# A change to a kernel

A Trainium2 kernel in raw Bass. Each change is traced through the code before it is run; then its result is given, and at the end why.

## The inputs

The reference program's inputs, by name, type and shape:

~~~text
x: float32 [2, 2048, 512]
ctx_2048: float32 [2, 154, 1024]
L0_attn_Wqkv: float32 [512, 1536]
L0_attn_bqkv: float32 [1536]
L0_attn_Wproj: float32 [512, 512]
L0_attn_bproj: float32 [512]
L0_attn_mapping: int32 [2048]
L0_xattn_Wq: float32 [512, 1024]
L0_xattn_Wkv: float32 [1024, 2048]
L0_xattn_null_kv: float32 [2, 64]
L0_xattn_Wout: float32 [1024, 512]
L0_xattn_ln_scale: float32 [512]
L0_xattn_ln_bias: float32 [512]
L0_ffn_Wr: float32 [512, 8]
L0_ffn_br: float32 [8]
L0_ffn_W1: float32 [8, 512, 512]
L0_ffn_b1: float32 [8, 512]
L0_ffn_W2: float32 [8, 512, 512]
L0_ffn_b2: float32 [8, 512]
~~~

## The kernel

This version passes the check below. Parts that the changes do not touch are left out, as marked.

~~~python
import concourse.bass as bass
from concourse import mybir
from concourse.alu_op_type import AluOpType as ALU
from contextlib import ExitStack
F32 = mybir.dt.float32
F32R = mybir.dt.float32r
I32 = mybir.dt.int32
ACT = mybir.ActivationFunctionType
AX = mybir.AxisListType
P = 128
B, M, D = 2, 2048, 512
T = B * M
NT = T // P
# ... lines 14 to 16 left out
H1, D1, SEG, DIL, BLK = 16, 32, 128, 4, 64
NSEG = M // SEG
# ... lines 19 to 22 left out
H2, D2, CTX, LC = 16, 64, 1024, 154
KC = CTX // P
REM = LC - P
# ... lines 26 to 28 left out
INNER = H2 * D2
KI = INNER // P
SCALE2 = float(D2) ** -0.5
# ... lines 32 to 36 left out
E = 8
CAP = T // E
ROW = D + 4
NOBODY = 2 * T
def need(eng, sem, value):
    if not isinstance(value, int) or value > 0:
        eng.wait_ge(sem, value)
def hold(eng, sem, value):
    if not isinstance(value, int) or value > 0:
        eng.wait_ge(sem, value)
        eng.nop(nofuse=True)
def rest_row(h, k):
    return 2 * k + h if h < 2 else P // 2 + 2 * k + h - 2
# ... lines 50 to 54 left out
def decoder_kernel(nc, x, ctx, wqkv, bqkv, wproj, bproj, mapping, wq2, wkv2, null_kv, wout, ln_scale, ln_bias,
# ... lines 56 to 62 left out
    slots_dram = nc.dram_tensor("slot_rows", (2 * T, ROW), F32, kind="Internal").ap()
    slot_tiles = slots_dram.rearrange("(n p) d -> p n d", p=P)
    with ExitStack() as keep:
        def sb(name, shape, dt=F32, stack=keep):
            return stack.enter_context(nc.sbuf_tensor(name, shape, dt))
        taken = []
        def sem(name):
            taken.append(nc.alloc_semaphore(name=name))
            return taken[-1]
# ... lines 72 to 75 left out
        banks = keep.enter_context(nc.psum_tensor("bank", [P, 8, 512], F32))
        bank = [banks[:, n, :] for n in range(8)]
        ident = sb("ident", [P, P])
# ... lines 79 to 85 left out
        lns_b = sb("lns_b", [P, D])
        lnb_b = sb("lnb_b", [P, D])
        br_b = sb("br_b", [P, E])
        wr_sb = sb("wr_sb", [P, KD, E])
        k2 = sb("k2", [P, B, KI, L2])
        v2_main = sb("v2_main", [P, B, INNER])
        v2_rest = sb("v2_rest", [P, B, 4, 2 * D2])
# ... lines 93 to 96 left out
        def lay(name, shape, dt, over, skip=0):
            return nc.alloc_sbuf_tensor_at(name, shape, dt, offset=place[over] + skip)
# ... lines 99 to 101 left out
        turned_h, turned_l = shared("turned_h", [P, KD, G * P], F32R), shared("turned_l", [P, KD, G * P], F32R)
# ... lines 103 to 110 left out
        with stage_a:
# ... lines 112 to 117 left out
            bproj_b = sb("bproj_b", [P, D], F32, stage_a)
            bq_col = sb("bq_col", [P, KD], F32, stage_a)
            idx_all = sb("idx_all", [P, NT], I32, stage_a)
            head_pick = sb("head_pick", [P, 32], F32, stage_a)
            head_spread = sb("head_spread", [P, KD, P], F32, stage_a)
            seg_tab = sb("seg_tab", [1, T // BLK], I32, stage_a)
            with ExitStack() as st:
                setup(nc, sem, lambda *a: sb(*a, stack=st), bank, x_rows, ctx, wqkv, bqkv, wproj, bproj, mapping, wkv2,
# ... lines 126 to 130 left out
            with ExitStack() as st:
                self_attention(nc, sem, lambda *a: sb(*a, stack=st), banks, x_rows, x_tiles, x1_tiles, ident, head_mask,
# ... lines 133 to 136 left out
        with ExitStack() as st:
            cross_attention(nc, sem, lambda *a: sb(*a, stack=st), banks, x1_tiles, out_tiles, slots_dram, slot_tiles,
# ... lines 139 to 141 left out
        with ExitStack() as st:
            experts(nc, sem, lambda *a: sb(*a, stack=st), bank, slot_tiles, out_rows, w1, b1, w2, b2, ident,
                    big_h, big_l, tiles, turned_h, turned_l, wide, rows)
def setup(nc, sem, sb, bank, x_rows, ctx, wqkv, bqkv, wproj, bproj, mapping, wkv2, null_kv, ln_scale, ln_bias, wr, br,
          slot_tiles, ident, upper, ones, head_mask, minus_half, rev, token_int, token_f, bproj_b, lns_b, lnb_b, br_b,
          wr_sb, k2, v2_main, v2_rest, wq_h, wq_l, wp_h, wp_l, bq_col, k1, v1, idx_all, head_pick, head_spread,
          seg_tab, lay, tiles):
    CB = 256
    NC = 2 * INNER // CB
    KB, HB = NC // 2, CB // P
    raw = lay("raw", [P, 2, 2048], F32, "rows")
    wc_h = lay("wc_h", [P, 2, 8, CB], F32R, "wide")
    wc_l = lay("wc_l", [P, 2, 8, CB], F32R, "wide", 16384)
    ct_h = lay("ct_h", [P, KC, 3 * P], F32R, "big_h")
    ct_l = lay("ct_l", [P, KC, 3 * P], F32R, "big_l")
    xk = tiles[:, :, :]
    main = xk.rearrange("p (a b) d -> p a (b d)", a=2)
    ctx_rest = lay("ctx_rest", [P, CTX], F32, "big_h", 12288)
    ctx_sb = [main[:, 0, :], main[:, 1, :], ctx_rest[:, :]]
    xkt = [(wp_h[:, :, :], wp_l[:, :, :]),
           tuple(a[:, :, :].rearrange("p k t -> p (k t)")[:, 0:KD * 512].rearrange("p (k t) -> p k t", k=KD)
                 for a in (ct_h, ct_l))]
    v_tmp = lay("v_tmp", [P, 2, D], F32, "big_l", 12288)
    v_last = v_tmp[:, :, :].rearrange("p a d -> p (a d)")
# ... lines 166 to 190 stand in the diff
    units = []
    for n in range(NC):
        units.append((wkv2[:, n * CB:(n + 1) * CB], 8, wc_h[:, n % 2, :, :], wc_l[:, n % 2, :, :]))
    for part in range(2):
        units.append((wqkv[:, (part + 1) * D:(part + 2) * D], 4,
                      *(a[:, part, :, :].rearrange("p k n -> p (k n)").rearrange("p (k n) -> p k n", k=4)
                        for a in (wc_h, wc_l))))
    wkv_a = [(units[NC + part][2], units[NC + part][3]) for part in range(2)]
    units.append((wqkv[:, 0:D], 4, wq_h[:, :, :], wq_l[:, :, :]))
    units.append((wproj[:, :], 4, wp_h[:, :, :], wp_l[:, :, :]))
    NU = len(units)
# ... lines 202 to 207 stand in the diff
        def _(sp):
            def load(u):
                src, chunks, _, _ = units[u]
# ... lines 211 to 276 stand in the diff
                               pattern=[[-32, 4]], channel_multiplier=1).then_inc(masks, 1)
            pool.wait_ge(masks, 8)
            pool.affine_select(out=head_mask[:, :], in_=head_mask[:, :], compare_op=ALU.is_ge, fill=0.0, base=31,
                               pattern=[[32, 4]], channel_multiplier=-1).then_inc(masks, 1)
            pool.iota(token_int[:, :], pattern=[[P, NT]], base=0, channel_multiplier=1).then_inc(masks, 1)
            pool.memset(v_tmp[:, 0, :], 0.0).then_inc(masks, 1)
            pool.wait_ge(masks, 11)
# ... lines 284 to 290 stand in the diff
                    pool.indirect_dma_start(out=xk[:, n, :], out_offset=None, in_=x_rows,
                                            in_offset=bass.IndirectOffsetOnAxis(ap=kidx[:, b, n:n + 1], axis=0))\
                        .then_inc(xk_loaded, 16)
                pool.wait_ge(xk_eps, b + 1)
                pool.tensor_tensor(rstd[:, :], var_eps[:, :], minus_half[:, :], ALU.pow).then_inc(xk_rstd, 1)
        @block.scalar
# ... lines 297 to 319 stand in the diff
                for c in range(HB if n < KB else 3):
                    act.wait_ge(kv_done, m + 1)
                    src = bank[2 + m % 3]
                    if n < KB:
# ... lines 324 to 349 stand in the diff
                    act.activation(k1[:, c, b * NSEG:b * NSEG + NSEG, :],
                                   bank[2 + m % 3][:, :].rearrange("p (s k) -> p s k", s=NSEG), ACT.Identity,
                                   bias=bk_col[:, c:c + 1]).then_inc(kv_evac, 1)
                    m += 1
                    if b == 0:
                        turn(CR + 4 + c)
                for n in range(4):
                    i = 4 * b + n
                    act.wait_ge(v_biased, i + 1)
                    for s in range(4):
                        for c in (2, 3):
                            last = act.activation(v1[32 * c:32 * c + 32, b * NSEG + 4 * n + s, :],
                                                  v_tmp[32 * s:32 * s + 32, i % 2, c * P:(c + 1) * P], ACT.Copy)
                    last.then_inc(v_copied_act, 1)
                if b == 0:
                    split(NC + 2)
                    split(NC + 3)
# ... lines 367 to 391 stand in the diff
                    last = dve.bn_stats(stats[:, n, :], xk[:, n, :])
                last.then_inc(xk_stats, 1)
                dve.wait_ge(xk_stats, b + 1)
                for n in range(4):
                    last = dve.bn_aggr(mv[:, n, :], stats[:, n, :])
                last.then_inc(xk_aggr, 1)
                dve.wait_ge(xk_aggr, b + 1)
                dve.tensor_scalar(var_eps[:, :], mv[:, :, 1], EPS1, None, ALU.add).then_inc(xk_eps, 1)
                dve.wait_ge(xk_rstd, b + 1)
# ... lines 401 to 434 stand in the diff
                    for k in range(4):
                        turn(CR + k)
                if u == XB + 3:
# ... lines 438 to 444 stand in the diff
                    i = 4 * b + n
                    dve.wait_ge(v_done, i + 1)
                    need(dve, v_copied, i - 1)
                    need(dve, v_copied_act, i - 1)
                    dve.tensor_tensor(v_tmp[:, i % 2, :], bank[5 + i % 2][:, :], bv_b[:, :], ALU.add)\
                        .then_inc(v_biased, 1)
                    dve.wait_ge(v_biased, i + 1)
                    for s in range(4):
                        for c in (0, 1):
                            last = dve.tensor_copy(v1[32 * c:32 * c + 32, b * NSEG + 4 * n + s, :],
                                                   v_tmp[32 * s:32 * s + 32, i % 2, c * P:(c + 1) * P])
                    last.then_inc(v_copied, 1)
                if b == 0:
                    split(NC + 2)
# ... lines 459 to 495 stand in the diff
            for b in range(B):
                xkt_h, xkt_l = xkt[b]
# ... lines 498 to 504 stand in the diff
                                       k == KD - 1)
                    last.then_inc(kv_done, 1)
                    m += 1
                    if b == 0:
                        turn_keys(1, c)
# ... lines 510 to 515 stand in the diff
                        last = product(pe, bank[5 + i % 2][:, :], t,
                                       [a[:, k, :] for a in wkv_a[1]], k == 0, k == KD - 1)
                    last.then_inc(v_done, 1)
def self_attention(nc, sem, sb, banks, x_rows, x_tiles, x1_tiles, ident, head_mask, minus_half, bproj_b, wq_h, wq_l,
                   wp_h, wp_l, bq_col, k1, v1, idx_all, head_pick, head_spread, seg_tab, wq2, wout, lay, floor, early, k2, big_h,
                   big_l, tiles, turned_h, turned_l, wide):
    xg, xt_h, xt_l = tiles, turned_h, turned_l
    qt = wide[:, :, 0:KD, :]
    (neg_top, total2, recip2), both_prob, wo_h, wo_l = early
    first_prob = both_prob[:, 0, :, :]
    wo_raw = nc.alloc_sbuf_tensor_at("a_wo_raw", [P, KI, D], F32, offset=floor + 32768)
    w_raw = lay("a_w_raw", [P, KD, INNER], F32, "big_l")
    at_h = lay("a_at_h", [P, 2, KD, P], F32R, "wide", 24576)
    at_l = lay("a_at_l", [P, 2, KD, P], F32R, "wide", 28672)
    xr = lay("a_xr", [P, G, D], F32, "rows")
    prob = lay("a_prob", [P, 2, D], F32, "rows", 8192)
    recip_t, mixed = lay("a_recip_t", [P, D], F32, "rows", 12288), lay("a_mixed", [P, D], F32, "rows", 14336)
    k_seg = sb("a_k_seg", [P, 4, KD, NKEY])
    v_seg = sb("a_v_seg", [P, 4, KD * D1])
# ... lines 535 to 545 left out
    s = {n: sem("a_" + n) for n in names}
    gathered = [sem(f"a_gathered{k}") for k in range(G)]
    wo_loaded = [sem(f"a_wo_loaded{u}") for u in range(4)]
    next_loaded = [sem(f"a_next_loaded{k}") for k in range(G)]
    xr_loaded = [sem(f"a_xr_loaded{t}") for t in range(G)]
    x1_stored = [sem(f"a_x1_stored{t}") for t in range(G)]
# ... lines 552 to 560 left out
    def part(a, u):
# ... lines 562 to 567 left out
    block = nc.Block()
    with block as block:
        @block.sync
        def _(sp):
            def load(n):
                k = n % G
                need(sp, x1_stored[k], 16 * (n // G))
                sp.dma_start(xr[:, k, :], x_tiles[:, n, :]).then_inc(xr_loaded[k], 16)
# ... lines 576 to 605 left out
        def _(pool):
# ... lines 607 to 632 left out
            def step(i, t, n):
# ... lines 634 to 643 left out
                if tiled(n):
                    hold(pool, xr_loaded[t], 16 * (i + 1))
                    pool.tensor_tensor(xr[:, t, :], xr[:, t, :], bproj_b[:, :], ALU.add).then_inc(s["res_biased"], 1)
# ... lines 647 to 657 left out
        def _(act):
            def expo(n):
                act.wait_ge(s["s_shifted"], n + 1)
                act.activation(prob[:, n % 2, :], prob[:, n % 2, :], ACT.Exp, scale=SCALE1).then_inc(s["s_exp"], 1)
            def q_copy(i, c):
                act.wait_ge(s["q_done"], KD * i + c + 1)
                if i == NG:
                    act.activation(wide[:, 0, c, :], q_bank[c % 2][:, :], ACT.Copy).then_inc(s["q_evac"], 1)
# ... lines 666 to 672 left out
            def recip_copy(n):
                act.wait_ge(s["recip_spread"], n + 1)
                act.activation(recip_t[:, :], r_bank[:, :], ACT.Copy).then_inc(s["recip_evac"], 1)
            def at_copy(n):
                act.wait_ge(s["a_norm"], n + 1)
                act.activation(at_h[:, n % 2, :, :], columns(mixed[:, :]), ACT.Copy).then_inc(s["a_high"], 1)
            def split(n):
                if n == SPLIT_AT[0]:
                    act.wait_ge(s["w_loaded"], 16 * KD)
                act.activation(piece(big_h, n), piece(w_raw, n), ACT.Copy).then_inc(s["w_high"], 1)
# ... lines 683 to 691 left out
            def wo_split(u):
# ... lines 693 to 695 left out
                act.activation(part(wo_h, u), part(wo_raw, u), ACT.Copy).then_inc(s["wo_high"], 1)
# ... lines 697 to 734 left out
        def _(dve):
            def row_stats(m):
# ... lines 737 to 745 left out
                dve.tensor_scalar(var_eps[:, k:k + 1], mv[:, k, 1:2], EPS1, None, ALU.add).then_inc(s["eps_done"], 1)
# ... lines 747 to 751 left out
            def shift(n):
# ... lines 753 to 757 left out
                dve.tensor_tensor(prob[:, n % 2, :].rearrange("p (h j q) -> p h j q", j=2, q=BLK), s3,
                                  top[:, n % 2, :].rearrange("p (h j q) -> p h j q", j=2, q=1)
                                  .to_broadcast([P, 4, 2, BLK]), ALU.subtract).then_inc(s["s_shifted"], 1)
# ... lines 761 to 765 left out
            def reciprocals(n):
                dve.wait_ge(s["sum_done"], n + 1)
                dve.tensor_scalar(total[:, :], sum_bank[:, 0:P], EPS_SUM, None, ALU.add).then_inc(s["sum_eps"], 1)
# ... lines 769 to 775 left out
            def at_rest(n):
                dve.wait_ge(s["a_high"], n + 1)
                dve.tensor_tensor(at_l[:, n % 2, :, :], columns(mixed[:, :]), at_h[:, n % 2, :, :].bitcast(F32),
                                  ALU.subtract).then_inc(s["a_low"], 1)
            def residual(n):
                dve.wait_ge(s["proj_done"], n + 1)
                dve.wait_ge(s["res_biased"], n + 1)
                dve.tensor_tensor(xr[:, n % G, :], o_bank[:, :], xr[:, n % G, :], ALU.add).then_inc(s["x1_made"], 1)
            def split(n):
                dve.wait_ge(s["w_high"], SPLIT_AT.index(n) + 1)
                dve.tensor_tensor(piece(big_l, n), piece(w_raw, n), piece(big_h, n).bitcast(F32), ALU.subtract)\
                    .then_inc(s["w_low"], 1)
# ... lines 788 to 837 left out
            def first_scale(b):
# ... lines 839 to 844 left out
                dve.tensor_tensor(p, p, heads.rearrange("p h (j k) -> p j k h", k=1)
                                  .to_broadcast([P, end - first, L2, 2]), ALU.mult).then_inc(s["e_scaled"], 1)
# ... lines 847 to 1003 left out
def cross_attention(nc, sem, sb, banks, x1_tiles, out_tiles, slots_dram, slot_tiles, w1, w2, ident, upper,
# ... lines 1005 to 1023 left out
    before = sb("b_before", [P, G + 1, E])
# ... lines 1025 to 1032 left out
    s = {n: sem("b_" + n) for n in names}
    xr_loaded = [sem(f"b_xr_loaded{k}") for k in range(2 * G)]
    x2_stored = [sem(f"b_x2_stored{k}") for k in range(2 * G)]
    first_rows = [sem(f"b_first_rows{k}") for k in range(G)]
    expert_loaded = [sem("b_expert_loaded0"), sem("b_expert_loaded1")]
    ln = {k: {n: sem(f"b_{k}_{n}") for n in ("stats", "aggr", "eps", "rstd")} for k in kinds}
# ... lines 1039 to 1060 left out
    def row(n):
        return rows[:, n // G % 2, n % G, 0:D]
    block = nc.Block()
    with block as block:
        @block.sync
        def _(sp):
            def load_rows(i):
                need(sp, s["scattered"], SENT[max(i - 1, 0)])
                for m in range(G * i, G * (i + 1)):
                    need(sp, x2_stored[m % (2 * G)], 16 * (m // (2 * G)))
                    sp.dma_start(row(m), x1_tiles[:, m, :]).then_inc(xr_loaded[m % (2 * G)], 16)
            def step(i, t, n):
                if tiled(n - 2):
                    need(sp, s["x2_made"], n - 1)
                    sp.dma_start(out_tiles[:, n - 2, :], row(n - 2)).then_inc(x2_stored[(n - 2) % (2 * G)], 16)
# ... lines 1076 to 1091 left out
            for k in range(G):
                sp.dma_start(rows[:, 0, k, :], slot_tiles[:, k, :]).then_inc(first_rows[k], 16)
        @block.gpsimd
        def _(pool):
# ... lines 1096 to 1107 left out
            def step(i, t, n):
# ... lines 1109 to 1115 left out
                if n == NT + 1:
                    scatter(LAST - 1)
                    scatter(LAST)
                    pool.sem_inc(s["scatter_issued"], 1)
                if tiled(n):
                    hold(pool, xr_loaded[n % (2 * G)], 16 * (n // (2 * G) + 1))
                    pool.tensor_tensor(row(n), row(n), lnb_b[:, :], ALU.add).then_inc(s["xr_biased"], 1)
# ... lines 1123 to 1130 left out
        def _(act):
# ... lines 1132 to 1140 left out
            def q_copy(i, c):
                need(act, s["q_done"], KI * (i - 1) + c + 1)
                act.activation(qt[:, i % 2, c, :], q_bank, ACT.Copy).then_inc(s["q_evac"], 1)
# ... lines 1144 to 1149 left out
            def xt_copy(i, k):
                need(act, s["x_turned"], G * (i - 1) + k + 1)
                act.activation(xt_h[:, :, k * P:(k + 1) * P],
                               (q_bank if k % 2 else xy_bank).rearrange("p (k t) -> p k t", k=KD),
                               ACT.Copy).then_inc(s["x_high"], 1)
            def ot_copy(n, u):
# ... lines 1156 to 1158 left out
                act.activation(ot_h[:, 4 * u:4 * u + 4, :], ot_bank[u].rearrange("p (c t) -> p c t", c=4),
                               ACT.Copy).then_inc(s["ot_high"], 1)
            def w_copy(n):
                need(act, s["w_done"], n + 1)
                need(act, s["x2_made"], n)
                act.activation(ws[:, :], w_bank, ACT.Copy).then_inc(s["w_evac"], 1)
# ... lines 1165 to 1172 left out
            def expert_split(k):
                m, cols = k // 4, slice(k % 4 * 512, k % 4 * 512 + 512)
                if k % 4 == 0:
                    act.wait_ge(expert_loaded[m], 16)
                act.activation(new_h[:, m, cols], new_raw[:, m, cols], ACT.Copy).then_inc(s["expert_high"], 1)
# ... lines 1178 to 1245 left out
        def _(dve):
            dve.memset(before[:, :, :], 0.0)
            def norm_stats(kind, count, src, eps):
                dve.bn_stats(stats[kind][:, :], src).then_inc(ln[kind]["stats"], 1)
# ... lines 1250 to 1263 left out
            def scale(n, b):
# ... lines 1265 to 1270 left out
                dve.tensor_tensor(p, p, heads.rearrange("p h (j k) -> p j k h", k=1)
                                  .to_broadcast([P, end - first, L2, 2]), ALU.mult).then_inc(s["s_scaled"], 1)
# ... lines 1273 to 1282 left out
            def ot_copy(n, u):
                need(dve, s["ot_high"], 2 * n + u + 1)
                dve.tensor_tensor(ot_l[:, 4 * u:4 * u + 4, :], ot_bank[u].rearrange("p (c t) -> p c t", c=4),
                                  ot_h[:, 4 * u:4 * u + 4, :].bitcast(F32), ALU.subtract).then_inc(s["ot_low"], 1)
# ... lines 1287 to 1297 left out
            def logits(n):
                need(dve, s["l_done"], n + 1)
                dve.scalar_tensor_tensor(logit[:, n % G, :], neg_wr[:, :], mean_var(n)[:, 0:1], xy_bank[:, 0:E],
                                         ALU.mult, ALU.add).then_inc(s["l_evac"], 1)
                need(dve, s["l_evac"], n + 1)
                need(dve, ln["y"]["rstd"], n + 1)
                dve.scalar_tensor_tensor(logit[:, n % G, :], logit[:, n % G, :], rstd["y"][:, n % G:n % G + 1],
                                         br_b[:, :], ALU.mult, ALU.add).then_inc(s["l_ready"], 1)
# ... lines 1306 to 1350 left out
            def route_slots(r):
# ... lines 1352 to 1372 left out
                dve.sem_inc(s["routed"], 1)
            def expert_split(k):
                m, cols = k // 4, slice(k % 4 * 512, k % 4 * 512 + 512)
                need(dve, s["expert_high"], k + 1)
                dve.tensor_tensor(new_l[:, m, cols], new_raw[:, m, cols], new_h[:, m, cols].bitcast(F32),
                                  ALU.subtract).then_inc(s["expert_low"], 1)
# ... lines 1379 to 1482 left out
        def _(pe):
            def turn_p(n, u):
# ... lines 1485 to 1489 left out
                for k in range(4):
                    if u == 0:
                        o = 2 * PAIR * k + 2 * P
                        src = flat[:, n % 2, o:o + P]
                    else:
                        o = 2 * PAIR * (u - 1) + (k if k < 2 else PAIR + 2 * (REM + 1) + k - 2)
                        src = flat[:, n % 2, o:o + 2 * P - 1:2]
# ... lines 1497 to 1568 left out
            def count(r):
                first, c = BATCHES[r]
                if r < LAST - 1:
                    bank = xy_bank
                    need(pe, s["y_evac"], first + G + 1)
                else:
                    bank = pt_bank
# ... lines 1576 to 1675 left out
def experts(nc, sem, sb, bank, slot_tiles, out_rows, w1, b1, w2, b2, ident, big_h, big_l, y, xt_h,
            xt_l, wide, rows):
    raw = wide[:, 0, :, :].rearrange("p c t -> p (c t)").rearrange("p (a n) -> p a n", a=2)
# ... lines 1679 to 1683 left out
    base = sb("c_base", [P, 2, G, D])
# ... lines 1685 to 1705 left out
    block = nc.Block()
    with block as block:
        @block.sync
        def _(sp):
            def load(e, par):
                if not (isinstance(e, int) and e == 0):
                    need(sp, s["based"], G * (e - 1))
                    need(sp, s["normed"], G * (e - 2))
                    need(sp, s["tails"], e - 1)
                    sp.dma_start(rows[:, par, :, :], slot_tiles[:, bass.ds(G * e, G), :])\
                        .then_inc(s[f"rows_loaded{par}"], 16)
                    for m, w in enumerate((w1, w2)):
                        need(sp, s["w_low"], 2 * (e - 2) + m + 1)
                        sp.dma_start(raw[:, m, :].rearrange("p (k n) -> p k n", k=KD),
                                     w[bass.ds(e, 1), :, :].rearrange("a (k p) n -> p (a k) n", p=P))\
                            .then_inc(s[f"w_loaded{m}"], 16)
                need(sp, s["h_relu"], KD * (e - 1))
                need(sp, s["scaled"], G * (e - 1))
                with nc.allow_non_contiguous_dma(reason="a bias by column"):
                    sp.dma_start(b1_col[:, par, :], b1[bass.ds(e, 1), :].rearrange("a (c p) -> p (a c)", p=P))\
                        .then_inc(s[f"b_loaded{par}"], 16)
                sp.dma_start(b2_b[:, par, :], b2[bass.ds(e, 1), :].to_broadcast([P, D]))\
                    .then_inc(s[f"b_loaded{par}"], 16)
# ... lines 1729 to 1845 left out
        def _(pe):
            def turn(e, k):
                need(pe, s["normed"], G * (e - 1) + k + 1)
                need(pe, s["x_low"], G * (e - 1) + k - 1)
                for c in range(KD):
                    last = pe.transpose(x_bank[k % 2][:, c * P:(c + 1) * P], y[:, k, c * P:(c + 1) * P], ident[:, :])
                last.then_inc(s["x_turned"], 1)
# ... lines 1853 to 1895 left out
~~~

## The check

Each version is built for the chip and then run in the instruction-level simulator with its race detector on. The run must end, and the outputs must be finite and agree with the reference within bounds. A version can fail by a data race, a semaphore race, a deadlock, NaN or inf, wrong values, a read of memory that it has not written, or a refusal by the build. The simulator fills memory that was never written with NaN and refuses most reads of bytes that still belong to an earlier tile.

## Change 1, to the kernel above

~~~diff
--- before.py
+++ after.py
@@ -166,25 +166,33 @@
     bk_col = sb("bk_col", [P, KD])
     bv_b = sb("bv_b", [P, D])
     null_k = sb("null_k", [P, 1])
-    map_raw = sb("map_raw", [P, NT], I32)
-    kmap = sb("kmap", [P, 4], I32)
+    map4 = lay("map4", [4, 512], I32, "turned_h")
+    map4_f = lay("map4_f", [4, 512], F32, "turned_h", 2048)
+    map16 = lay("map16", [16, P], I32, "turned_h", 4096)
+    map16_f = lay("map16_f", [16, P], F32, "turned_h", 4608)
+    cols = lay("cols", [9, P], F32, "turned_h", 5120)
+    seg_raw = lay("seg_raw", [1, T // BLK // B], I32, "turned_h", 5632)
     kidx = sb("kidx", [P, B, 4], I32)
-    seg_raw = sb("seg_raw", [1, T // BLK], I32)
     empty_row = sb("empty_row", [P, ROW])
     stats = sb("stats", [P, 4, 6])
     mv = sb("mv", [P, 4, 2])
     var_eps = sb("var_eps", [P, 4])
     rstd = sb("rstd", [P, 4])
-    maps_loaded, biases_loaded = sem("maps_loaded"), sem("biases_loaded")
+    keys_loaded, maps_loaded, cols_loaded = sem("keys_loaded"), sem("maps_loaded"), sem("cols_loaded")
+    keys_cast, keys_turned, keys_placed = sem("keys_cast"), sem("keys_turned"), sem("keys_placed")
+    maps_cast, tabs_turned, cols_placed = sem("maps_cast"), sem("tabs_turned"), sem("cols_placed")
+    half_loaded, half_high, half_low = sem("half_loaded"), sem("half_high"), sem("half_low")
+    biases_loaded, segs_loaded = sem("biases_loaded"), sem("segs_loaded")
+    rest_copied, rest_added = sem("rest_copied"), sem("rest_added")
     ctx_loaded = [sem("ctx_loaded0"), sem("ctx_loaded1"), sem("ctx_loaded_rest")]
     raw_loaded = [sem("raw_loaded0"), sem("raw_loaded1")]
     raw_high, raw_low = sem("raw_high"), sem("raw_low")
     spread_made = sem("spread_made")
     zeroed, masks, tables = sem("zeroed"), sem("masks"), sem("tables")
-    ctx_zeroed, null_k_loaded, null_v_loaded = sem("ctx_zeroed"), sem("null_k_loaded"), sem("null_v_loaded")
+    ctx_zeroed, null_v_loaded = sem("ctx_zeroed"), sem("null_v_loaded")
     prefilled, empty_made, rest_placed = sem("prefilled"), sem("empty_made"), sem("rest_placed")
     turned, turned_high, turned_low = sem("turned"), sem("turned_high"), sem("turned_low")
-    kv_done, block_done, kv_evac = sem("kv_done"), sem("block_done"), sem("kv_evac")
+    kv_done, kv_evac = sem("kv_done"), sem("kv_evac")
     xk_loaded, xk_stats, xk_aggr, xk_eps = sem("xk_loaded"), sem("xk_stats"), sem("xk_aggr"), sem("xk_eps")
     xk_rstd, xk_norm, v_done, v_biased = sem("xk_rstd"), sem("xk_norm"), sem("v_done"), sem("v_biased")
     v_copied, v_copied_act = sem("v_copied"), sem("v_copied_act")
@@ -202,6 +210,9 @@
     CR = 3 * 2
     CTX_COLS = 2 * P + 32 * B
     XB = 2
+    TURN_BANKS = (0, 1, 5, 6)
+    ends = [HB * min(n + 1, KB) + 3 * max(n + 1 - KB, 0) for n in range(NC)]
+    rests = [ends[n] - 1 for n in range(KB, NC)]
     block = nc.Block()
     with block as block:
         @block.sync
@@ -211,66 +222,72 @@
                 need(sp, raw_low, u - 1)
                 sp.dma_start(raw[:, u % 2, :].rearrange("p (k n) -> p k n", k=chunks),
                              src.rearrange("(k p) n -> p k n", p=P)).then_inc(raw_loaded[u % 2], 16)
+            def prefill(a):
+                if a == 0:
+                    sp.wait_ge(empty_made, 2)
+                sp.dma_start(slot_tiles[:, 4 * a:4 * a + 4, :],
+                             empty_row[:, :].rearrange("p (a d) -> p a d", a=1).to_broadcast([P, 4, ROW]))\
+                    .then_inc(prefilled, 16)
+            sp.dma_start(map4[:, :], mapping.rearrange("(n f) -> n f", n=4)).then_inc(keys_loaded, 16)
             for b in range(B):
                 sp.dma_start(ctx_sb[b], ctx[b, 0:P, :]).then_inc(ctx_loaded[b], 16)
-            load(0)
             sp.wait_ge(ctx_zeroed, 1)
             for b in range(B):
                 sp.dma_start(ctx_sb[2][32 * b:32 * b + REM, :], ctx[b, P:LC, :]).then_inc(ctx_loaded[2], 16)
-            with nc.allow_non_contiguous_dma(reason="small tables by column"):
-                sp.dma_start(kmap[:, :], mapping.rearrange("(n p f) -> p n f", p=P, f=DIL)[:, :, 0])\
-                    .then_inc(maps_loaded, 16)
-                for b in range(B):
-                    sp.dma_start(map_raw[:, b * 16:(b + 1) * 16],
-                                 mapping.rearrange("(n p) -> p n", p=P)).then_inc(maps_loaded, 16)
-                    sp.dma_start(seg_raw[0:1, b * 32:(b + 1) * 32],
-                                 mapping.rearrange("(a n f) -> a n f", a=1, f=BLK)[:, :, 0]).then_inc(maps_loaded, 16)
+            first = units[0][0].rearrange("(k p) n -> p k n", p=P)
+            for a in range(2):
+                sp.dma_start(raw[:, 0, 1024 * a:1024 * a + 1024].rearrange("p (k n) -> p k n", k=4),
+                             first[:, 4 * a:4 * a + 4, :]).then_inc(half_loaded if a == 0 else raw_loaded[0], 16)
+            sp.dma_start(map16[:, :], mapping.rearrange("(n p) -> n p", p=P)).then_inc(maps_loaded, 16)
+            sp.dma_start(cols[0:8, :], bqkv[0:2 * D].rearrange("(c p) -> c p", p=P)).then_inc(cols_loaded, 16)
+            for s in range(2):
+                sp.dma_start(cols[8:9, s * D2:(s + 1) * D2], null_kv[0:1, :]).then_inc(cols_loaded, 16)
             load(1)
-            with nc.allow_non_contiguous_dma(reason="small biases by column"):
-                sp.dma_start(bq_col[:, :], bqkv[0:D].rearrange("(c p) -> p c", p=P)).then_inc(biases_loaded, 16)
-                sp.dma_start(bk_col[:, :], bqkv[D:2 * D].rearrange("(c p) -> p c", p=P)).then_inc(biases_loaded, 16)
-                sp.dma_start(bv_b[:, :], bqkv[2 * D:3 * D].partition_broadcast(P)).then_inc(biases_loaded, 16)
-                sp.dma_start(bproj_b[:, :], bproj.partition_broadcast(P)).then_inc(biases_loaded, 16)
-                sp.dma_start(lns_b[:, :], ln_scale.partition_broadcast(P)).then_inc(biases_loaded, 16)
-                sp.dma_start(lnb_b[:, :], ln_bias.partition_broadcast(P)).then_inc(biases_loaded, 16)
-                sp.dma_start(br_b[:, :], br.partition_broadcast(P)).then_inc(biases_loaded, 16)
+            with nc.allow_non_contiguous_dma(reason="one entry of a block's 64"):
+                sp.dma_start(seg_raw[0:1, :], mapping.rearrange("(a n f) -> a n f", a=1, f=BLK)[:, :, 0])\
+                    .then_inc(segs_loaded, 16)
+            load(2)
+            load(3)
+            sp.dma_start(bv_b[:, :], bqkv[2 * D:3 * D].partition_broadcast(P)).then_inc(biases_loaded, 16)
+            sp.dma_start(bproj_b[:, :], bproj.partition_broadcast(P)).then_inc(biases_loaded, 16)
+            load(4)
+            sp.dma_start(lns_b[:, :], ln_scale.partition_broadcast(P)).then_inc(biases_loaded, 16)
+            sp.dma_start(lnb_b[:, :], ln_bias.partition_broadcast(P)).then_inc(biases_loaded, 16)
+            sp.dma_start(br_b[:, :], br.partition_broadcast(P)).then_inc(biases_loaded, 16)
+            with nc.allow_non_contiguous_dma(reason="32 bytes of a row"):
                 sp.dma_start(wr_sb[:, :, :], wr.rearrange("(k p) e -> p k e", p=P)).then_inc(biases_loaded, 16)
-                for s in range(2):
-                    sp.dma_start(null_k[s * D2:(s + 1) * D2, :], null_kv[0, :].rearrange("(d a) -> d a", a=1))\
-                        .then_inc(null_k_loaded, 16)
-                sp.wait_ge(zeroed, 1)
-                for b in range(B):
-                    for h in range(4):
-                        sp.dma_start(v2_rest[rest_row(h, REM):rest_row(h, REM) + 1, b, :, h % 2 * D2:(h % 2 + 1) * D2],
-                                      null_kv[1:2, :].rearrange("a (o d) -> a o d", o=1).to_broadcast([1, 4, D2]))\
-                            .then_inc(null_v_loaded, 16)
-            for u in range(2, NU):
+            for u in range(5, NC + 2):
                 load(u)
-            sp.wait_ge(kv_evac, KB * HB + KB * 3)
+                for a in range(2 * (u - 5), min(2 * (u - 5) + 2, 8)):
+                    prefill(a)
             sp.wait_ge(zeroed, 1)
+            for b in range(B):
+                for h in range(4):
+                    sp.dma_start(v2_rest[rest_row(h, REM):rest_row(h, REM) + 1, b, :, h % 2 * D2:(h % 2 + 1) * D2],
+                                 null_kv[1:2, :].rearrange("a (o d) -> a o d", o=1).to_broadcast([1, 4, D2]))\
+                        .then_inc(null_v_loaded, 16)
+            for u in range(NC + 2, NU):
+                load(u)
+            sp.wait_ge(rest_added, NC - KB)
             for b in range(B):
                 for h in range(4):
                     sp.dma_start(v2_rest[rest_row(h, 0):rest_row(h, REM - 1) + 1:2, b, :,
                                         h % 2 * D2:(h % 2 + 1) * D2],
                                  v_last[32 * b:32 * b + REM, :].rearrange("p (g h d) -> p g h d", g=4, h=4)
                                  [:, :, h, :]).then_inc(rest_placed, 16)
-            sp.wait_ge(empty_made, 2)
-            sp.dma_start(slot_tiles[:, 0:NT, :],
-                         empty_row[:, :].rearrange("p (a d) -> p a d", a=1).to_broadcast([P, NT, ROW]))\
-                .then_inc(prefilled, 16)
-            sp.wait_ge(prefilled, 16)
+            sp.wait_ge(prefilled, 16 * 8)
             sp.wait_ge(rest_placed, 16 * 4 * B)
         @block.gpsimd
         def _(pool):
-            pool.memset(ctx_sb[2], 0.0).then_inc(ctx_zeroed, 1)
             pool.memset(ident[:, :], 0.0).then_inc(masks, 1)
+            pool.wait_ge(masks, 1)
+            pool.affine_select(out=ident[:, :], in_=ident[:, :], compare_op=ALU.not_equal, fill=1.0, base=0,
+                               pattern=[[-1, P]], channel_multiplier=1).then_inc(masks, 1)
             pool.memset(upper[:, :], 1.0).then_inc(masks, 1)
             pool.memset(head_mask[:, :], 1.0).then_inc(masks, 1)
             pool.memset(ones[:, :], 1.0).then_inc(masks, 1)
             pool.memset(minus_half[:, :], -0.5).then_inc(masks, 1)
-            pool.wait_ge(masks, 5)
-            pool.affine_select(out=ident[:, :], in_=ident[:, :], compare_op=ALU.not_equal, fill=1.0, base=0,
-                               pattern=[[-1, P]], channel_multiplier=1).then_inc(masks, 1)
+            pool.wait_ge(masks, 6)
             pool.affine_select(out=upper[:, :], in_=upper[:, :], compare_op=ALU.is_ge, fill=0.0, base=0,
                                pattern=[[1, P]], channel_multiplier=-1).then_inc(masks, 1)
             pool.affine_select(out=head_mask[:, :], in_=head_mask[:, :], compare_op=ALU.is_ge, fill=0.0, base=0,
@@ -284,7 +301,7 @@
             spread = v_tmp[:, 0, :].rearrange("p (c h d) -> p c h d", c=4, h=4)
             pool.affine_select(out=spread, in_=spread, compare_op=ALU.not_equal, fill=1.0, base=0,
                                pattern=[[-8, 4], [-32, 4], [0, 32]], channel_multiplier=1).then_inc(masks, 1)
-            pool.wait_ge(tables, 1)
+            pool.wait_ge(keys_placed, 1)
             for b in range(B):
                 pool.wait_ge(turned, CR + 4 * b)
                 for n in range(4):
@@ -297,23 +314,29 @@
         def _(act):
             def split(u):
                 if 2 <= u < NC + 2:
-                    act.wait_ge(block_done, u - 1)
+                    act.wait_ge(kv_done, ends[u - 2])
                 act.wait_ge(raw_loaded[u % 2], 16 * (u // 2 + 1))
                 act.activation(units[u][2], raw[:, u % 2, :].rearrange("p (k n) -> p k n", k=units[u][1]), ACT.Copy)\
                     .then_inc(raw_high, 1)
+            def first_split(a):
+                act.wait_ge(half_loaded if a == 0 else raw_loaded[0], 16)
+                act.activation(units[0][2][:, 4 * a:4 * a + 4, :],
+                               raw[:, 0, 1024 * a:1024 * a + 1024].rearrange("p (k n) -> p k n", k=4), ACT.Copy)\
+                    .then_inc(half_high if a == 0 else raw_high, 1)
             def turn(r):
                 act.wait_ge(turned, r + 1)
-                if r < CR:
+                src = bank[TURN_BANKS[r % 4]][:, :].rearrange("p (k t) -> p k t", k=4)
+                if r < 4:
                     dst = ct_h[:, 4 * (r % 2):4 * (r % 2) + 4, (r // 2) * P:(r // 2 + 1) * P]
+                elif r < CR:
+                    dst, src = ct_h[:, 4 * (r % 2):4 * (r % 2) + 4, 2 * P:2 * P + 64], src[:, :, 0:64]
                 else:
                     dst = xkt[(r - CR) // 4][0][:, :, ((r - CR) % 4) * P:((r - CR) % 4 + 1) * P]
-                act.activation(dst, bank[r % 2][:, :].rearrange("p (k t) -> p k t", k=4), ACT.Copy)\
-                    .then_inc(turned_high, 1)
-            for r in range(4):
+                act.activation(dst, src, ACT.Copy).then_inc(turned_high, 1)
+            for r in range(CR):
                 turn(r)
-            split(0)
-            for r in range(4, CR):
-                turn(r)
+            for a in range(2):
+                first_split(a)
             m = 0
             for n in range(NC):
                 split(n + 1)
@@ -324,26 +347,27 @@
                         main, rest = (0, P) if c == 0 else (REM + 1, 0)
                         act.activation(k2[:, :, HB * n + c, main:main + P],
                                        src[:, 0:2 * P].rearrange("p (b k) -> p b k", b=B), ACT.Copy, scale=SCALE2)
-                        last = act.activation(k2[:, :, HB * n + c, rest:rest + REM],
-                                              src[:, 2 * P:2 * P + 64].rearrange("p (b k) -> p b k", b=B)[:, :, 0:REM],
-                                              ACT.Copy, scale=SCALE2)
+                        act.activation(k2[:, :, HB * n + c, rest:rest + REM],
+                                       src[:, 2 * P:2 * P + 64].rearrange("p (b k) -> p b k", b=B)[:, :, 0:REM],
+                                       ACT.Copy, scale=SCALE2).then_inc(kv_evac, 1)
                     elif c < 2:
-                        last = act.activation(v2_main[:, c, (n - KB) * CB:(n - KB + 1) * CB], src[:, 0:CB], ACT.Copy)
+                        act.activation(v2_main[:, c, (n - KB) * CB:(n - KB + 1) * CB], src[:, 0:CB], ACT.Copy)\
+                            .then_inc(kv_evac, 1)
                     else:
                         act.wait_ge(spread_made, 1)
-                        last = act.activation(v_last[0:64, (n - KB) * CB:(n - KB + 1) * CB], src[0:64, 0:CB], ACT.Copy)
-                    last.then_inc(kv_evac, 1)
+                        act.activation(v_last[0:64, (n - KB) * CB:(n - KB + 1) * CB], src[64:128, 0:CB], ACT.Copy)\
+                            .then_inc(rest_copied, 1)
                     m += 1
                 if n == XB:
                     for k in range(4):
                         turn(CR + k)
-            act.wait_ge(null_k_loaded, 32)
+            act.wait_ge(cols_placed, 1)
             for c, place in ((0, LC), (1, REM)):
                 act.activation(k2[:, :, c::2, place:place + 1],
                                null_k[:, 0:1].rearrange("p (a b c) -> p a b c", a=1, b=1)
                                .to_broadcast([P, B, KI // 2, 1]), ACT.Copy, scale=SCALE2)
             split(NC + 1)
-            act.wait_ge(biases_loaded, 16 * 8)
+            act.wait_ge(biases_loaded, 16 * 6)
             for b in range(B):
                 for c in range(KD):
                     act.wait_ge(kv_done, m + 1)
@@ -367,25 +391,32 @@
             act.wait_ge(null_v_loaded, 16 * 4 * B)
         @block.vector
         def _(dve):
-            dve.memset(v2_rest[:, :, :, :], 0.0).then_inc(zeroed, 1)
-            dve.memset(empty_row[:, :], 0.0).then_inc(empty_made, 1)
-            dve.wait_ge(empty_made, 1)
-            dve.memset(empty_row[:, D + 1:D + 2].bitcast(I32), NOBODY).then_inc(empty_made, 1)
             def split(u):
                 dve.wait_ge(raw_high, u + 1)
                 dve.tensor_tensor(units[u][3], raw[:, u % 2, :].rearrange("p (k n) -> p k n", k=units[u][1]),
                                   units[u][2].bitcast(F32), ALU.subtract)\
                     .then_inc(raw_low, 1)
+            def first_split(a):
+                dve.wait_ge(half_high if a == 0 else raw_high, 1)
+                part = slice(4 * a, 4 * a + 4)
+                dve.tensor_tensor(units[0][3][:, part, :],
+                                  raw[:, 0, 1024 * a:1024 * a + 1024].rearrange("p (k n) -> p k n", k=4),
+                                  units[0][2][:, part, :].bitcast(F32), ALU.subtract)\
+                    .then_inc(half_low if a == 0 else raw_low, 1)
             def turn(r):
                 dve.wait_ge(turned_high, r + 1)
+                src = bank[TURN_BANKS[r % 4]][:, :].rearrange("p (k t) -> p k t", k=4)
                 if r < CR:
-                    cols = (slice(None), slice(4 * (r % 2), 4 * (r % 2) + 4), slice((r // 2) * P, (r // 2 + 1) * P))
-                    high, low = ct_h[cols], ct_l[cols]
+                    part = slice(4 * (r % 2), 4 * (r % 2) + 4)
+                    cols = slice((r // 2) * P, (r // 2 + 1) * P) if r < 4 else slice(2 * P, 2 * P + 64)
+                    high, low = ct_h[:, part, cols], ct_l[:, part, cols]
+                    src = src if r < 4 else src[:, :, 0:64]
+                    if r >= 4:
+                        dve.tensor_tensor(ct_h[:, part, 2 * P + 64:3 * P], src, high.bitcast(F32), ALU.subtract)
                 else:
-                    cols = (slice(None), slice(None), slice(((r - CR) % 4) * P, ((r - CR) % 4 + 1) * P))
-                    high, low = (a[cols] for a in xkt[(r - CR) // 4])
-                dve.tensor_tensor(low, bank[r % 2][:, :].rearrange("p (k t) -> p k t", k=4), high.bitcast(F32),
-                                  ALU.subtract).then_inc(turned_low, 1)
+                    part = (slice(None), slice(None), slice(((r - CR) % 4) * P, ((r - CR) % 4 + 1) * P))
+                    high, low = (a[part] for a in xkt[(r - CR) // 4])
+                dve.tensor_tensor(low, src, high.bitcast(F32), ALU.subtract).then_inc(turned_low, 1)
             def norm(b):
                 dve.wait_ge(xk_loaded, 64 * (b + 1))
                 for n in range(4):
@@ -401,34 +432,53 @@
                 for n in range(4):
                     dve.tensor_scalar(xk[:, n, :], xk[:, n, :], mv[:, n, 0:1], rstd[:, n:n + 1], ALU.subtract,
                                       ALU.mult).then_inc(xk_norm, 1)
-            for r in range(4):
+            def rest_add(n):
+                dve.wait_ge(rest_copied, n - KB + 1)
+                part = v_last[0:64, (n - KB) * CB:(n - KB + 1) * CB]
+                dve.tensor_tensor(part, bank[2 + (ends[n] - 1) % 3][0:64, 0:CB], part, ALU.add).then_inc(rest_added, 1)
+            dve.memset(ctx_sb[2][0:64, :], 0.0).then_inc(ctx_zeroed, 1)
+            dve.wait_ge(keys_loaded, 16)
+            dve.tensor_scalar(map4_f[:, :], map4[:, :], M - 1, None, ALU.min).then_inc(keys_cast, 1)
+            turn(0)
+            turn(1)
+            dve.wait_ge(keys_turned, 1)
+            for b in range(B):
+                last = dve.tensor_scalar(kidx[:, b, :], bank[7][:, 0:4], float(b * M), None, ALU.add)
+            last.then_inc(keys_placed, 1)
+            for r in range(2, CR):
                 turn(r)
-            split(0)
-            for r in range(4, CR):
-                turn(r)
-            dve.wait_ge(maps_loaded, 16 * (2 * B + 1))
-            for b in range(B):
-                last = dve.tensor_scalar(kidx[:, b, :], kmap[:, :], M - 1, b * M, ALU.min, ALU.add)
-            last.then_inc(tables, 1)
-            for b in range(B):
-                dve.tensor_scalar(idx_all[:, 16 * b:16 * b + 16], map_raw[:, 16 * b:16 * b + 16], M - 1, b * M,
-                                  ALU.min, ALU.add)
-            dve.tensor_scalar(seg_raw[:, :], seg_raw[:, :], 7, None, ALU.arith_shift_right).then_inc(tables, 1)
-            dve.wait_ge(tables, 2)
-            for b in range(B):
-                dve.tensor_scalar(seg_tab[:, 32 * b:32 * b + 32], seg_raw[:, 32 * b:32 * b + 32], NSEG - 1, b * NSEG,
-                                  ALU.min, ALU.add)
+            for a in range(2):
+                first_split(a)
+            dve.wait_ge(maps_loaded, 16)
+            dve.tensor_scalar(map16_f[:, :], map16[:, :], M - 1, None, ALU.min).then_inc(maps_cast, 1)
+            dve.memset(v2_rest[:, :, :, :], 0.0).then_inc(zeroed, 1)
+            dve.memset(empty_row[:, :], 0.0).then_inc(empty_made, 1)
+            dve.wait_ge(empty_made, 1)
+            dve.memset(empty_row[:, D + 1:D + 2].bitcast(I32), NOBODY).then_inc(empty_made, 1)
             for e in range(E):
                 dve.memset(rev[:, e:e + 1], float(E - e))
-            dve.wait_ge(masks, 10)
+            dve.wait_ge(masks, 12)
             dve.tensor_copy(token_f[:, :], token_int[:, :])
             dve.tensor_copy(head_pick[:, :].rearrange("p (h d) -> p h d", h=4),
                             head_mask[:, :].rearrange("p (h d) -> p h d", d=1).to_broadcast([P, 4, 8]))
-            dve.wait_ge(masks, 12)
             dve.tensor_copy(head_spread[:, :, :].rearrange("p c m -> p (c m)"), v_tmp[:, 0, :])\
                 .then_inc(spread_made, 1)
-            for u in range(1, NC + 2):
+            split(1)
+            dve.wait_ge(tabs_turned, 1)
+            for b in range(B):
+                dve.tensor_scalar(idx_all[:, 16 * b:16 * b + 16], bank[7][:, 4:20], float(b * M), None, ALU.add)
+            dve.tensor_copy(bq_col[:, :], bank[7][:, 20:24])
+            dve.tensor_copy(bk_col[:, :], bank[7][:, 24:28])
+            dve.tensor_copy(null_k[:, :], bank[7][:, 28:29]).then_inc(cols_placed, 1)
+            dve.wait_ge(segs_loaded, 16)
+            dve.tensor_scalar(seg_raw[:, :], seg_raw[:, :], 7, None, ALU.arith_shift_right).then_inc(tables, 1)
+            dve.wait_ge(tables, 1)
+            for b in range(B):
+                dve.tensor_scalar(seg_tab[:, 32 * b:32 * b + 32], seg_raw[:, :], NSEG - 1, b * NSEG, ALU.min, ALU.add)
+            for u in range(2, NC + 2):
                 split(u)
+                if KB < u <= NC:
+                    rest_add(u - 1)
                 if u == XB:
                     norm(0)
                 if u == XB + 1:
@@ -438,7 +488,7 @@
                     norm(1)
             for n in range(4):
                 turn(CR + 4 + n)
-            dve.wait_ge(biases_loaded, 16 * 8)
+            dve.wait_ge(biases_loaded, 16 * 6)
             dve.wait_ge(rest_placed, 16 * 4 * B)
             for b in range(B):
                 for n in range(4):
@@ -459,37 +509,61 @@
                     split(NC + 3)
         @block.tensor
         def _(pe):
-            pe.wait_ge(masks, 9)
             def turn(r, src):
-                need(pe, turned_low, r - 1)
+                need(pe, turned_low, r - 3)
                 for k in range(4):
-                    last = pe.transpose(bank[r % 2][:, k * P:(k + 1) * P], src(k), ident[:, :])
+                    from_ = src(k)
+                    rows_ = 64 if 4 <= r < CR else P
+                    last = pe.transpose(bank[TURN_BANKS[r % 4]][:, k * P:k * P + rows_], from_,
+                                        ident[0:rows_, 0:rows_])
                 last.then_inc(turned, 1)
+            def evicted(m):
+                if m >= 3:
+                    if m - 3 in rests:
+                        pe.wait_ge(rest_added, rests.index(m - 3) + 1)
+                    else:
+                        pe.wait_ge(kv_evac, m - 2 - sum(r < m - 3 for r in rests))
+            pe.wait_ge(masks, 2)
+            pe.wait_ge(keys_cast, 1)
+            pe.transpose(bank[7][:, 0:4], map4_f[:, 0:4 * P:4], ident[0:4, 0:4]).then_inc(keys_turned, 1)
             for r in range(CR):
                 pe.wait_ge(ctx_loaded[r // 2], 16 if r < 4 else 32)
-                turn(r, lambda k, r=r: ctx_sb[r // 2][:, (4 * (r % 2) + k) * P:(4 * (r % 2) + k + 1) * P])
+                rows_ = P if r < 4 else 64
+                turn(r, lambda k, r=r: ctx_sb[r // 2][0:rows_, (4 * (r % 2) + k) * P:(4 * (r % 2) + k + 1) * P])
             def turn_keys(b, n):
                 pe.wait_ge(xk_norm, 4 * b + n + 1)
                 turn(CR + 4 * b + n, lambda k: xk[:, n, k * P:(k + 1) * P])
             pe.wait_ge(turned_low, CR)
             m = 0
             for n in range(NC):
-                pe.wait_ge(raw_low, n + 1)
+                if n > 0:
+                    pe.wait_ge(raw_low, n + 1)
                 for c in range(HB if n < KB else 3):
-                    need(pe, kv_evac, m - 2)
+                    evicted(m)
                     for k in range(KC):
+                        if n == 0 and c == 0 and k == 0:
+                            pe.wait_ge(half_low, 1)
+                        if n == 0 and c == 0 and k == 4:
+                            pe.wait_ge(raw_low, 1)
                         if n < KB:
                             w = [a[:, n % 2, k, c * P:(c + 1) * P] for a in (wc_h, wc_l)]
                             last = product(pe, bank[2 + m % 3][:, 0:CTX_COLS], w,
                                            [a[:, k, 0:CTX_COLS] for a in (ct_h, ct_l)], k == 0, k == KC - 1)
-                        else:
+                        elif c < 2:
                             t = [a[:, k, c * P:(c + 1) * P] for a in (ct_h, ct_l)]
                             last = product(pe, bank[2 + m % 3][:, 0:CB], t,
                                            [a[:, n % 2, k, :] for a in (wc_h, wc_l)], k == 0, k == KC - 1)
+                        else:
+                            for a in (wc_h, wc_l):
+                                last = pe.matmul(bank[2 + m % 3][:, 0:CB], ct_h[:, k, 2 * P:3 * P], a[:, n % 2, k, :],
+                                                 start=k == 0 and a is wc_h, stop=k == KC - 1 and a is wc_l)
                     last.then_inc(kv_done, 1)
                     m += 1
-                pe.wait_ge(kv_done, m)
-                pe.sem_inc(block_done, 1)
+                if n == 0:
+                    pe.wait_ge(maps_cast, 1)
+                    pe.wait_ge(cols_loaded, 48)
+                    pe.transpose(bank[7][:, 4:20], map16_f[:, :], ident[0:16, 0:16])
+                    pe.transpose(bank[7][:, 20:29], cols[:, :], ident[0:9, 0:9]).then_inc(tabs_turned, 1)
                 if n == XB:
                     for k in range(4):
                         turn_keys(0, k)
@@ -498,7 +572,7 @@
                 pe.wait_ge(turned_low, CR + 4 * b + 4)
                 pe.wait_ge(raw_low, NC + 1)
                 for c in range(KD):
-                    need(pe, kv_evac, m - 2)
+                    evicted(m)
                     for k in range(KD):
                         w = [a[:, k, c * P:(c + 1) * P] for a in wkv_a[0]]
                         last = product(pe, bank[2 + m % 3][:, :], w, [a[:, k, :] for a in (xkt_h, xkt_l)], k == 0,
@@ -510,6 +584,8 @@
                 pe.wait_ge(raw_low, NC + 2)
                 for n in range(4):
                     i = 4 * b + n
+                    if i < 2:
+                        pe.wait_ge(turned_low, CR + 5 + i)
                     need(pe, v_biased, i - 1)
                     for k in range(KD):
                         t = [a[:, k, n * P:(n + 1) * P] for a in (xkt_h, xkt_l)]
~~~

### Trace

1. Hunks in order.
- Declarations: `map4`, `map4_f`, `map16`, `map16_f`, `cols` and `seg_raw` are laid over `turned_h` at 0 to 5760; `kmap` and `map_raw` go. New semaphores replace `block_done` and `null_k_loaded`.
- Constants: `TURN_BANKS`, `ends`, `rests`.
- sync: loads reordered, unit 0 in two halves, `prefill` in eight parts, tables loaded by row.
- gpsimd: `ident` first; waits for `keys_placed`.
- scalar: `first_split`, four turn banks, rest rows copied from PSUM partitions 64:128, new `cols_placed` and bias waits.
- vector: ctx memset, key table, halves, `rest_add`, tables from bank 7.
- tensor: bank 7 transposes, 64-row turns, `evicted`, rest product with `ct_h[:, k, 2 * P:3 * P]`, guards on banks 5 and 6.

2. Layout. `map4` 0..2047, `map4_f` 2048..4095, `map16` 4096..4607, `map16_f` 4608..5119, `cols` 5120..5631, `seg_raw` 5632..5759. No overlap. `turned_h` is `[P, KD, G * P]`, 2048·G bytes; G's line is left out, but `wide`/`prob` layouts do not touch it. No other setup line names `turned_h`. The `place` entry for it is made in left-out lines.

3. Key table. `map4[n, f] = mapping[512n + f]`; `map4_f[:, 0:4 * P:4]` gives 128 columns, so bank 7 column n holds `mapping[512n + 4p]`, the old `kmap`. Minimum with M-1 is taken before, b*M added after; integers below 4096 are exact in fp32. Is in.T @ identity shaped right? [4,128] with `ident[0:4, 0:4]` gives [128,4]. Yes.

4. Other tables. `map16` transposed gives `mapping[128n + p]` in columns 4:20, and `idx_all` takes 16 per b. `cols` rows 0..3 are bq, 4..7 bk, row 8 null key twice; the nine columns 20:29 are read as 20:24, 24:28, 28:29. `cols_loaded` gets 1+2 DMAs = 48. `seg_raw` has 4096/64/2 = 32 entries, used for both b. `tables` rises once and is awaited at 1. All agree.

5. Does the PE write to bank 7 meet the DVE read of columns 0:4? The pair of transposes follows block 0's products, which passed `pe.wait_ge(raw_low, 1)`; that increment stands on DVE after the two `kidx` writes, which are also signalled in order. The later DVE reads wait for `tabs_turned`, on the second transpose. The Trainium skill (PSUM page) has a first_mm clear bits and not data, so columns 4:20 survive the transpose into 20:29. Closed.

6. Masks count: memset 1, ident select 2, four memsets 6, upper 7, head 8, wait 8, head 9, iota 10, memset 11, spread 12. PE at 2 needs only `ident`; the ident select waits for 1. Could a later memset's increment stand in for the select? The select is earlier on the same pool queue, which the skill calls strict FIFO per Q7, and the instruction completes when all cores are done; core k serves its own 16 partitions of each instruction in turn, so a later completion implies the earlier one. Closed. DVE now waits 12 before all its copies.

7. Context rest. DVE zeroes rows 0:64, DMAs fill 32b..32b+25 after `ctx_zeroed`. Turns 4 and 5 read rows 0:64 with `ident[0:64, 0:64]` and write 64 columns at k*128; ScalarE and VectorE read `src[:, :, 0:64]`. `ct_h` columns 256:320 hold high, 320:384 get src-high, `ct_l` 256:320 low. Columns 320:384 of `ct_l` are unwritten; are they read? K products use 0:320; c < 2 uses up to 256; the rest product reads only `ct_h`. Not read.

8. Turn banks. r waits `turned_low` ≥ r-3, that is turn r-4 finished, the last user of the bank. r=6..9 use 5,6,0,1; r=10..13 use 5,6,0,1. V products i=0 and 1 use banks 5 and 6, guarded by `turned_low` 11 and 12, which are r=10 and r=11. i=2 has `v_biased` 1. DVE runs turns 10..13 before waiting on `v_done`, ScalarE runs them inside its K loop, so no cycle.

9. Counts. NC=8, KB=4, `ends` = 2,4,6,8,11,14,17,20; `rests` = 10,13,16,19. `evicted(11)`: `kv_evac` ≥ 9, positions 0..8. `evicted(13)`: `rest_added` 1. `evicted(14)`: 12-1 = 11, correct for 0..11 less one. `evicted(22)`: `rest_added` 4. `evicted(23)`: 21-4 = 17. Good. `split(9)` waits `kv_done` 20, all blocks. The increments are on matmuls, which complete in order, so dropping `block_done` loses nothing.

10. Rest rows. ScalarE waits `kv_done` m+1 and `spread_made`, copies partitions 64:128 to `v_last[0:64]`, increments `rest_copied`; DVE then adds rows 0:64 from bank 2+(ends[n]-1)%3, the same bank as m. The sum is high·(wh+wl) + low·(wh+wl). PSUM reads are one after the other, and PE reuses the bank only after `rest_added`. One PSUM operand in the add. The start flag is set only for k=0 with `wc_h`. Sync's placement DMAs wait for 4 adds; rest adds run at u=5..8, four. Correct.

11. Deadlock at u=5: DVE `split(5)` needs ScalarE's n=4 split, waiting `kv_done` 8; `rest_add(4)` needs position 10, which needs only `raw_low` 5 and `kv_evac` 8. `split(6)` then needs `kv_done` 11. No cycle. `norm(1)` waits on turned 10, reached after block 2.

12. Halves. Half 0 covers k 0..3 (1024 words), half 1 raises `raw_loaded[0]` to 16; load(2) reaches 32 as split(2) expects, and waits `raw_low` 1, which follows both halves on DVE. PE waits `half_low` before k=0 and `raw_low` 1 before k=4.

13. Sync. load(2) needs `raw_low` 1, load(3) 2, load(4) 3; maps, cols and segs are issued before load(2), so DVE's waits for `tabs_turned` and `segs_loaded` can be met. Prefill: u=5..8 issue a=0..7, 8×4 = 32 tiles, `prefilled` 128. Biases: bv, bproj, lns, lnb, br, wr = 6. Loads 10 and 11 need `raw_low` 9 and 10, reached before DVE waits `rest_placed`.

14. Contiguity guard. Do the null value and broadcast loads, now outside `allow_non_contiguous_dma`, need it? Their innermost runs are unit step, like the `rest_placed` and `b2_b` transfers that stand outside it. `br_b` has 32-byte rows, and `wr` keeps the guard for that size; the builder's exact test is not printed. A small residual doubt.

15. Correction to step 2: the remark on other layouts proves nothing about size. `turned_h` holds 2048·G bytes and 5760 needs G ≥ 3. `xt_copy` writes `q_bank`'s KD blocks per k, and `load_rows` steps by G with `big`, `rows` as `[.., G, D]`; `a_prob` at 8192 over `rows` right behind `a_xr` of G·2048 bytes fixes G at 4. The space is 8192.

16. Semaphores grow by 12; the total cannot be formed from printed lines. Weighing all: every bank, count and new read closed. The riskiest access is DVE's in-place `rest_add` beside PE's bank reuse, closed by `pe.wait_ge(rest_added, rests.index(m - 3) + 1)`. The forecast is a pass, with a little doubt left for the build.

Verdict before the run: it passes the check (chance of passing: 84 in 100).

### Result

The version passed the check. It also gave the right result on a Trainium2 chip.

## Why change 1 passed

A near version failed with a semaphore race:

~~~text
SemaphoreRace: DVE (I-426) waits for semaphore $101 maps_loaded >= 16, which can be met by SP (I-76) (incremented it to 16) and also by SP (I-81) (incremented it to 32): on hardware the wait may pass after either.
~~~

From that version to this one:

~~~diff
--- before.py
+++ after.py
@@ -183,5 +183,5 @@
     maps_cast, tabs_turned, cols_placed = sem("maps_cast"), sem("tabs_turned"), sem("cols_placed")
     half_loaded, half_high, half_low = sem("half_loaded"), sem("half_high"), sem("half_low")
-    biases_loaded = sem("biases_loaded")
+    biases_loaded, segs_loaded = sem("biases_loaded"), sem("segs_loaded")
     rest_copied, rest_added = sem("rest_copied"), sem("rest_added")
     ctx_loaded = [sem("ctx_loaded0"), sem("ctx_loaded1"), sem("ctx_loaded_rest")]
@@ -246,5 +246,5 @@
             with nc.allow_non_contiguous_dma(reason="one entry of a block's 64"):
                 sp.dma_start(seg_raw[0:1, :], mapping.rearrange("(a n f) -> a n f", a=1, f=BLK)[:, :, 0])\
-                    .then_inc(maps_loaded, 16)
+                    .then_inc(segs_loaded, 16)
             load(2)
             load(3)
@@ -471,5 +471,5 @@
             dve.tensor_copy(bk_col[:, :], bank[7][:, 24:28])
             dve.tensor_copy(null_k[:, :], bank[7][:, 28:29]).then_inc(cols_placed, 1)
-            dve.wait_ge(maps_loaded, 32)
+            dve.wait_ge(segs_loaded, 16)
             dve.tensor_scalar(seg_raw[:, :], seg_raw[:, :], 7, None, ALU.arith_shift_right).then_inc(tables, 1)
             dve.wait_ge(tables, 1)
~~~

The easiest place to break is the small table loads, now consumed one at a time. SP issues `map16` and later `seg_raw`, and nothing makes the second wait until DVE has taken the first. Here each has its own semaphore: `maps_loaded` is raised by one DMA, so `dve.wait_ge(maps_loaded, 16)` can only mean that `map16` has landed. `seg_raw` raises `segs_loaded`.

In the near version both raised `maps_loaded`, and DVE waited for 16 and later 32. The message names that wait, with SP (I-76) and SP (I-81) as rival increments; these are the `map16` and `seg_raw` loads, the only two DMAs that raise `maps_loaded` there. The lines that differ remove this rivalry.

The deciding rule comes from the message: a wait must not be one that can also be met by an increment it did not count, which happens when that increment is ordered neither after the wait nor after the increments the wait counted. The DMA page agrees: two DMAs in flight on one semaphore can fill each other's count, so DVE could cast `map16` before it had landed. That outcome on a chip was not run. The kernel before the change was protected by waiting for the full total, `16 * (2 * B + 1)`, before any table was used. The new `cols_loaded` likewise collects three DMAs but is awaited only at 48, their total.

The trace in hindsight. The forecast was right, but no step asked the deciding question. Step 13 tested only that the waits "can be met", not which DMA meets them; step 4 counted `cols_loaded` to 48 but never set the lone DMA of `maps_loaded` beside `segs_loaded`.

Step 15 is false in "fixes G at 4": `a_prob` at 8192 behind `a_xr` of 2048·G bytes gives only G ≤ 4. Its `rows` as `[.., G, D]` is false too: `rows[:, par, :, :]` takes whole rows of `slot_tiles`, which are `ROW` = 516 words. G's line and the `place` entry are left out, so steps 2 and 15 rest partly on unseen lines.

The counts 9, 11 and 17 for `kv_evac`, 12 for `masks` and the net 12 semaphores recount correctly. The pass settles step 14's doubt about the contiguity guard and step 16's about the semaphore total.

To carry over. When a change splits one wait for the total of several DMAs into earlier partial waits, check for each wait that only the intended DMAs can supply its count; otherwise order the later load after the wait or after the loads it counts, or give each separately consumed load its own semaphore.
